# A change to a kernel

A Trainium2 kernel in raw Bass. Each change is traced through the code before it is run; then its result is given, and at the end why.

## The inputs

From the reference program:

~~~python
kernel_name = 'mk_audio_tower_d1_tok_audfeat512_r4_428c8b'
~~~

The reference program's inputs, by name, type and shape:

~~~text
x: float32 [16, 512, 128]
L0_tok_W0: float32 [128, 1024]
L0_tok_b0: float32 [128]
L0_tok_pos0: float32 [1, 127, 128]
L0_tok_W1: float32 [128, 2048]
L0_tok_b1: float32 [128]
L0_tok_pos1: float32 [1, 63, 128]
L0_tok_W2: float32 [128, 4096]
L0_tok_b2: float32 [128]
L0_tok_pos2: float32 [1, 31, 128]
L0_tok_scale_emb: float32 [3, 128]
L0_attn_w_qkv: float32 [384, 128]
L0_attn_w_agg: float32 [128, 128]
L0_attn_b_agg: float32 [128]
L0_ffn_expert_weights: float32 [1024, 2]
L0_ffn_expert_indices: int32 [1024, 2]
L0_ffn_w1: float32 [8, 128, 512]
L0_ffn_w2: float32 [8, 512, 128]
~~~

## The kernel

This version passes the check below. Parts that the changes do not touch are left out, as marked.

~~~python
from contextlib import ExitStack
import concourse.bass as bass
from concourse import mybir
F32 = mybir.dt.float32
F32R = mybir.dt.float32r
I32 = mybir.dt.int32
U32 = mybir.dt.uint32
ALU = mybir.AluOpType
ACT = mybir.ActivationFunctionType
AX_X = mybir.AxisListType.X
P = 128
BATCH, CTX = 16, 512
PATCHES = (8, 16, 32)
N_SCALE = tuple((CTX - p) // (p // 2) + 1 for p in PATCHES)
N_AT = (0, N_SCALE[0], N_SCALE[0] + N_SCALE[1])
N = sum(N_SCALE)
N0 = 104
N1 = N - N0
TILE_N = (N0, N1)
NE = N + 1
NB = -(-N // 32)
TAPS = sum(PATCHES)
TAP_AT = (0, PATCHES[0], PATCHES[0] + PATCHES[1])
GROUP = 8
GROUPS = BATCH // GROUP
HEADS, DH = 8, 16
HALF = HEADS // 2
EPS = 1e-5
PHASES = 4
T_FFN, TOP_K, EXPERTS, FFN = 1024, 2, 8, 512
FC = FFN // P
N_TILES = T_FFN * TOP_K // P + EXPERTS - 1
FFN_B = -(-T_FFN // N)
FJ = 2 * FFN_B
COLS = FJ * TOP_K
def ffn_rows(b, t):
    return max(0, min(TILE_N[t], T_FFN - N * b - N0 * t))
FFN_TILES = [(b, t) for b in range(FFN_B) for t in range(2) if ffn_rows(b, t)]
def table(b, t):
    return FFN_B * t + b
ROW = 132
ID, WEIGHT = P, P + 1
NO_TOKEN = 4096.0
E0 = 7
ROUND_TILES = (3, 3, 3, 3, 3, 3, 3, 2)
ROUNDS = len(ROUND_TILES)
ROUND = max(ROUND_TILES)
TILES_BEFORE = [sum(ROUND_TILES[:n]) for n in range(ROUNDS + 1)]
assert TILES_BEFORE[-1] == N_TILES
WT_PARTS = ((0, 4), (4, 8), (8, 16), (16, 24), (24, 32), (32, 40), (40, 48), (48, 56))
X_SUBS = (2, 2)
X_PARTS = (tuple((0, 0, ph, ph + 1) for ph in range(PHASES))
           + tuple((g, sub, ph, ph + 2) for g, sub in ((0, 1), (1, 0), (1, 1)) for ph in (0, 2)))
def unit(scale, g, b0, nb):
    return scale, g, ((0, N_SCALE[scale], b0, nb),)
UNITS = (unit(0, 0, 0, 4), unit(1, 0, 0, 4), unit(2, 0, 0, 8), unit(0, 0, 4, 4), unit(1, 0, 4, 4),
         unit(0, 1, 0, 4), unit(1, 1, 0, 8), unit(2, 1, 0, 8), unit(0, 1, 4, 4))
FIRST = 3
UNIT_AT = {0: 0, 1: 127, 2: 190}
PLAN = {-2: (0, 3, 11, 0, 0, 0), -1: (0, 4, 6, 0, 12, 12), 0: (16, 8, 0, 0, 7, 8), 1: (0, 5, 4, 0, 9, 6), 2: (0, 5, 5, 0, 9, 5),
        3: (0, 4, 5, 0, 16, 10), 4: (0, 8, 8, 0, 14, 6), 5: (0, 8, 8, 0, 12, 6), 6: (0, 5, 4, 0, 9, 6)}
PLACES = 6
MAX_ROW = (1, 3)
FIRST_ZEROS = 13
LAST_ZEROS = (3, 3)
FIRSTS = (0, 2, 1, 0)
SECOND = (2, 1, 0, 1)
C_IDENT, C_TRI, C_ONES, C_IOTA = 0, P, 2 * P, 3 * P
C_THR = C_IOTA + COLS * EXPERTS
C_LT = C_THR + P
C_TILE = C_LT + 64
C_IDS = C_TILE + N_TILES * EXPERTS
C_SEL = C_IDS + COLS
C_FREE = C_SEL + 2 * P
C_END = C_FREE + 1
def piece_cols(piece):
    return piece[1] * piece[3]
FIRST_TAPS = (0, 1, 4, 5, 2, 3, 6, 7)
def steps_of(u):
    scale, g, pieces = UNITS[u]
    if u == 0:
        return [(u, k, i, c) for k in range(3) for c in FIRST_TAPS for i in range(len(pieces))]
    ks = (0, 1, 2) if u < FIRST else (0, 2, 1)
    return [(u, k, i, c) for i in range(len(pieces)) for k in ks for c in range(PATCHES[scale])]
LEFT = [s for u in range(FIRST, len(UNITS)) for s in steps_of(u)]
def unit_ends():
    ends, at = {}, 0
    for c in sorted(PLAN):
        for half in range(2):
            much = sum(PLAN[c][3:] if half else PLAN[c][:3])
            for s in LEFT[at:at + much]:
                if s == steps_of(s[0])[-1]:
                    assert s is LEFT[at + much - 1], (c, half, s)
                    ends[(c, half)] = s[0]
            at += much
    assert at == len(LEFT), (at, len(LEFT))
    return ends
UNIT_ENDS = unit_ends()
def units_for(b):
    return 1 + max(u for u, (scale, g, pieces) in enumerate(UNITS)
                   if any(GROUP * g + p[2] <= b < GROUP * g + p[2] + p[3] for p in pieces))
def x_parts_for(g, piece, taps):
    first, n, b0, nb = piece
    size = GROUP // X_SUBS[g]
    subs = range(b0 // size, (b0 + nb - 1) // size + 1)
    phases = {c % PHASES for c in taps}
    return 1 + max(m for m, (gg, sub, p0, p1) in enumerate(X_PARTS)
                   if gg == g and sub in subs and phases & set(range(p0, p1)))
def build(nc, x0, x1, wt, pos, bias, wqkv, wagg, bagg, consts, ew, ei, w1, w2, z0, out):
    with ExitStack() as ctx:
        def sb(name, shape, dt=F32):
            return ctx.enter_context(nc.sbuf_tensor(name, shape, dt))
        def sem(name):
            return ctx.enter_context(nc.semaphore(name))
# ... lines 115 to 171 left out
        with nc.sbuf_tensor("counts", [P, 2, COLS, EXPERTS], F32) as counts, \
                nc.sbuf_tensor("onehot", [P, COLS, EXPERTS], F32) as onehot, \
                nc.sbuf_tensor("ahead0", [P, 16 + COLS, EXPERTS], F32) as ahead0, \
                nc.sbuf_tensor("ahead1", [P, 16 + COLS, EXPERTS], F32) as ahead1, \
                nc.sbuf_tensor("rank", [P, COLS, EXPERTS], F32) as rank, \
                nc.sbuf_tensor("cmp_t", [P, EXPERTS, 16], F32) as cmp_t, \
                nc.sbuf_tensor("te_t", [P, N_TILES, EXPERTS], F32) as te_t:
# ... lines 179 to 182 left out
        def x_shape(g):
            return [P, X_SUBS[g], PHASES, CTX // PHASES, GROUP // X_SUBS[g]]
        with nc.sbuf_tensor("x_raw0", x_shape(0), F32) as x_raw0, \
                nc.sbuf_tensor("x_hi0", x_shape(0), F32R) as x_hi0, \
                nc.sbuf_tensor("x_raw1", x_shape(1), F32) as x_raw1, \
                nc.sbuf_tensor("x_hi1", x_shape(1), F32R) as x_hi1, \
                nc.sbuf_tensor("w_raw", [P, TAPS, P], F32) as w_raw, \
                nc.sbuf_tensor("w_hi", [P, TAPS, P], F32R) as w_hi:
            pass
        with nc.sbuf_tensor("x_lo0", x_shape(0), F32R) as x_lo0, \
                nc.sbuf_tensor("x_gap0", x_shape(0), F32), \
                nc.sbuf_tensor("x_lo1", x_shape(1), F32R) as x_lo1, \
                nc.sbuf_tensor("x_gap1", x_shape(1), F32), \
                nc.sbuf_tensor("w_lo", [P, TAPS, P], F32R) as w_lo:
# ... lines 197 to 207 left out
        s_ps = ctx.enter_context(nc.psum_tensor("s_ps", [P, 4, 512], F32))
        m_ps = ctx.enter_context(nc.psum_tensor("m_ps", [P, 3, 512], F32))
        e_ps = ctx.enter_context(nc.psum_tensor("e_ps", [P, 512], F32))
        last_probs = w1_sb[:].rearrange("p e f -> p (e f)")[:, 0:2 * HALF * 2 * NE].rearrange(
            "p (b t u n) -> p b t u n", b=2, t=HALF, u=2)
        def q_hi(b):
            return pair_a[:, b % 2, :, 0]
        def k_a(b):
            return pair_a[:, b % 2, :, 1]
        def q_lo(b):
            return pair_b[:, b % 2, :, 1]
        def k_b(b):
            return pair_b[:, b % 2, :, 0]
        def qk_ps():
            return m_ps[:, 0, 0:2 * N].rearrange("p (w n) -> p w n", w=2)
        def agg_bank(b):
            return e_ps[:, 2 * P:4 * P] if b == BATCH - 2 else m_ps[:, 0, 2 * P:4 * P]
        def pair_of(banks):
            return m_ps[:, 1:3] if banks == 2 else s_ps[:, 2 * banks:2 * banks + 2]
        z_dram = nc.dram_tensor("z_slots", (N_TILES * P, ROW), F32, kind="Internal").ap()
# ... lines 228 to 235 left out
        zero_set, z_cleared = sem("zero_set"), sem("z_cleared")
# ... lines 237 to 251 left out
        max_half, max_placed, nmaxT_ready = sem("max_half"), sem("max_placed"), sem("nmaxT_ready")
        s2_done, probs_ready = sem("s2_done"), sem("probs_ready")
        pv_done, o_raw_ready, o_tok_ready = sem("pv_done"), sem("o_raw_ready"), sem("o_tok_ready")
        rden_ready, o_ready, oT_ready = sem("rden_ready"), sem("o_ready"), sem("oT_ready")
        agg_done, h1_ready = sem("agg_done"), sem("h1_ready")
        stored = [sem(f"stored{i}") for i in range(2)]
        route = sem("route")
        onehot_ready, counted, counts_ready, routed = (
            sem("onehot_ready"), sem("counted"), sem("counts_ready"), sem("routed"))
        stats2_ready, mv2_ready = sem("stats2_ready"), sem("mv2_ready")
        eps2_added, rstd2_ready, z2_ready = sem("eps2_added"), sem("rstd2_ready"), sem("z2_ready")
        z2_twice, idx_ready, slot_w_ready = sem("z2_twice"), sem("idx_ready"), sem("slot_w_ready")
        scattered = [sem(f"scattered{i}") for i in range(2)]
        zs_in, zs_turned, zsT_ready = sem("zs_in"), sem("zs_turned"), sem("zsT_ready")
        w1_ready, w2_ready, hid_done, hidT_ready = sem("w1_ready"), sem("w2_ready"), sem("hid_done"), sem("hidT_ready")
        y_done, y_ready = sem("y_done"), sem("y_ready")
        y_last_done, y_last = sem("y_last_done"), sem("y_last")
        y_out = [sem(f"y_out{i}") for i in range(2)]
        first_stored, pairs_ready = sem("first_stored"), sem("pairs_ready")
        block = ctx.enter_context(nc.Block())
        @block.sync
        def _(sp):
            def load_wt(n):
                lo, hi = WT_PARTS[n]
                sp.dma_start(w_raw[:, lo:hi], wt[:, lo:hi]).then_inc(wt_in[n], 16)
            def load_x(m):
                g, sub, p0, p1 = X_PARTS[m]
                sp.dma_start(x_raw[g][:, sub, p0:p1], x_of[g][:, sub, p0:p1]).then_inc(x_in[m], 16)
            load_x(0)
# ... lines 281 to 304 left out
            def load_experts(lo, hi):
                sp.wait_ge(tok_done, units_for(GROUP - 1))
                sp.dma_start(w1_sb[:, lo:hi], w1[lo:hi].rearrange("e h f -> h e f")).then_inc(w1_in, 16)
                sp.dma_start(w2_sb[:, lo:hi], w2[lo:hi].rearrange("e (c p) d -> p e c d", p=P)).then_inc(w2_in, 16)
            def place(b, pair, odd, u, parts):
                half = HALF * DH
                to, of = pair[odd:P:2, b % 2, u], qk[half * u:half * (u + 1), parts]
                sp.dma_start(to.bitcast(F32), of.bitcast(F32)).then_inc(qk_placed[b % 2], 16)
# ... lines 313 to 325 left out
            def store_h1k(b):
                sp.wait_ge(h1_ready, b + 1)
                sp.dma_start(out[b][0:N0, :], h1k[0:N0, b, 0, :]).then_inc(first_stored, 16)
                sp.dma_start(out[b][N0:N, :], h1k[0:N1, b, 1, :]).then_inc(first_stored, 16)
            def store_h1(b):
                sp.wait_ge(h1_ready, b + 1)
                if b == BATCH - 1:
                    for i in range(2):
                        sp.wait_ge(y_out[i], 16 * sum(ROUND_TILES[i::2]))
                sp.dma_start(out[b][0:N0, :], h1[0:N0, b % 2, 0, :]).then_inc(stored[b % 2], 16)
                if b == BATCH - 1:
                    return
                sp.dma_start(out[b][N0:N, :], h1[0:N1, b % 2, 1, :]).then_inc(stored[b % 2], 16)
            def load_zs(n):
                if n:
                    sp.wait_ge(zs_turned, n)
                    sp.wait_ge(idx_ready, n)
                    sp.wait_ge(slot_w_ready, n)
                sp.dma_start(zs[:, 0:ROUND_TILES[n], :],
                             z_dram[TILES_BEFORE[n] * P:TILES_BEFORE[n + 1] * P, :].rearrange("(i p) d -> p i d", p=P)
                             ).then_inc(zs_in, 16)
# ... lines 347 to 370 left out
        def _(pool):
# ... lines 372 to 384 left out
            def stage1(b):
                if b == 0:
                    pool.wait_ge(agg_in, 32)
                pool.wait_ge(mv_ready, b * 2 + 2)
                g.tensor_tensor(var_eps[:], mv[:, :, 1], eps_t[:], ALU.add).then_inc(eps_added, 1)
                pool.wait_ge(eps_added, b + 1)
                g.tensor_tensor(rstd[:], var_eps[:], mhalf_t[:], ALU.pow).then_inc(rstd_ready, 1)
            def keep_h(b):
                pool.wait_ge(z_ready, b * 2 + 2)
                if b > 3:
                    pool.wait_ge(h1_ready, b - 3)
                g.tensor_tensor(hb[:, b % 4], h_sb[:], bagg_sb[:].unsqueeze(1).to_broadcast([P, 2, P]),
                                ALU.add).then_inc(hb_ready, 1)
            def ffn_rstd(b):
                pool.wait_ge(mv2_ready, 2 * b + 2)
                g.tensor_tensor(var_eps2[:], mv2[:, :, 1], eps_t[:], ALU.add).then_inc(eps2_added, 1)
                pool.wait_ge(eps2_added, b + 1)
                g.tensor_tensor(rstd2[:], var_eps2[:], mhalf_t[:], ALU.pow).then_inc(rstd2_ready, 1)
# ... lines 403 to 415 left out
            def scatter(b, t, k):
                n, col = ffn_rows(b, t), table(b, t) * TOP_K + k
                g.indirect_dma_start(
                    z_dram, bass.IndirectOffsetOnAxis(ap=slot_u[0:n, col:col + 1], axis=0),
                    z2[0:n, b % 2, t, k, :], None).then_inc(scattered[b % 2], 16)
            def first_scores(b, blk):
                pool.wait_ge(s1_done, 2 * b + blk + 1)
            def second_scores(b, blk):
                pool.wait_ge(s2_done, 2 * b + blk + 1)
            def scatter_y(n, i):
                if not (0 <= n < ROUNDS and i < ROUND_TILES[n]):
                    return
                if n == ROUNDS - 1:
                    pool.wait_ge(y_last, i + 1)
                else:
                    pool.wait_ge(y_ready, TILES_BEFORE[n] + i + 1)
                if i == 0:
                    pool.wait_ge(idx_ready, n + 1)
                if i:
                    pool.wait_ge(y_out[n % 2], 16 * (sum(ROUND_TILES[n % 2:n:2]) + i))
                elif n:
                    pool.wait_ge(y_out[(n - 1) % 2], 16 * sum(ROUND_TILES[(n - 1) % 2:n:2]))
                else:
                    pool.wait_ge(first_stored, 32 * FFN_B)
# ... lines 440 to 442 left out
            def fetch_w1(n, lo, hi):
                if not 0 <= n < ROUNDS:
                    return
                for i in range(lo, min(hi, ROUND_TILES[n])):
                    e = pool.value_load(te_i[0:1, TILES_BEFORE[n] + i:TILES_BEFORE[n] + i + 1],
                                        min_val=0, max_val=EXPERTS - 1)
                    if n:
                        pool.wait_ge(hid_done, TILES_BEFORE[n - 1] + i + 1)
                    g.tensor_copy(w1_now[:, i, :],
                                  w1_sb[:, bass.ds(e, 1), :].rearrange("p a f -> p (a f)")).then_inc(w1_ready, 1)
            def fetch_w2(n):
                if not 0 <= n < ROUNDS:
                    return
                for i in range(ROUND_TILES[n]):
                    e = pool.value_load(te_i[0:1, TILES_BEFORE[n] + i:TILES_BEFORE[n] + i + 1],
                                        min_val=0, max_val=EXPERTS - 1)
                    if n:
                        pool.wait_ge(y_done, n)
                    g.tensor_copy(w2_now[:, i].rearrange("p c d -> p (c d)"),
                                  w2_sb[:, bass.ds(e, 1), :, :].rearrange("p a c d -> p (a c d)")).then_inc(w2_ready, 1)
# ... lines 463 to 513 left out
        def _(act):
            s = nc.scalar
            def h_copy(b):
                act.wait_ge(h_turned, b + 1)
                if b:
                    act.wait_ge(hb_ready, b)
                    act.wait_ge(z_ready, 2 * b)
                s.copy(h_sb[:], m_ps[:, 1, 0:2 * P].rearrange("p (t d) -> p t d", t=2)).then_inc(h_ready, 1)
            def zT_copy(b):
                act.wait_ge(z_turned, b + 1)
                s.copy(zT[:], m_ps[:, 2, 0:N]).then_inc(zT_ready, 1)
            def qk_high(b):
                act.wait_ge(qk_done, b + 1)
                if b:
                    act.wait_ge(qk_placed[(b - 1) % 2], 16 * PLACES * ((b - 1) // 2 + 1))
                s.copy(qk[:, 0:2, 0:N], qk_ps()).then_inc(qk_hi_ready, 1)
            def exps(b, blk):
                n = TILE_N[blk]
                act.wait_ge(s2_done, 2 * b + blk + 1)
                for f in range(2):
                    s.activation(probs[0:n, blk, 2 * f:2 * f + 2].rearrange("p t u n -> p t (u n)"),
                                 s_ps[0:n, 2 * f:2 * f + 2, 0:2 * NE], ACT.Exp,
                                 scale=DH ** -0.5).then_inc(probs_ready, 1)
            def half_nmaxT_copy(b):
                act.wait_ge(max_placed, b + 1)
                s.copy(nmaxT[0:64], e_ps[0:64, 0:NE]).then_inc(max_half, 1)
            def o_raw_copy(b):
                act.wait_ge(pv_done, b + 1)
                if b:
                    act.wait_ge(o_tok_ready, b)
                s.copy(o_raw[:].rearrange("p r j i -> p r (j i)")[:, :, 0:N],
                       m_ps[:, 0, 0:2 * N].rearrange("p (r n) -> p r n", r=2)).then_inc(o_raw_ready, 1)
            def weigh_y(n):
                if not 0 <= n < ROUNDS - 1:
                    return
                act.wait_ge(y_done, n + 1)
                if n >= 2:
                    act.wait_ge(y_out[n % 2], 16 * sum(ROUND_TILES[n % 2:n:2]))
                act.wait_ge(slot_w_ready, n + 1)
                for i in range(ROUND_TILES[n]):
                    at = TILES_BEFORE[n] + i
                    s.activation(y_sb[:, n % 2, i, :], e_ps[:, i * P:(i + 1) * P], ACT.Copy,
                                 scale=slot_w[:, at:at + 1]).then_inc(y_ready, 1)
            def last_y(i):
                n, at = ROUNDS - 1, TILES_BEFORE[ROUNDS - 1] + i
                act.wait_ge(y_last_done, i + 1)
                if i == 0:
                    act.wait_ge(y_out[n % 2], 16 * sum(ROUND_TILES[n % 2:n:2]))
                    act.wait_ge(slot_w_ready, n + 1)
                s.activation(y_sb[:, n % 2, i, :], e_ps[:, i * P:(i + 1) * P], ACT.Copy,
                             scale=slot_w[:, at:at + 1]).then_inc(y_last, 1)
            def last_exps(b):
                act.wait_ge(w1_ready, N_TILES)
                for i, (banks, f, blk) in enumerate(zip(SECOND, (0, 0, 1, 1), (0, 1, 0, 1))):
                    n = TILE_N[blk]
                    if i == 2:
                        o_raw_copy(b - 1)
                    act.wait_ge(s2_done, 2 * b + i + 1)
                    s.activation(last_probs[0:n, blk, 2 * f:2 * f + 2].rearrange("p t u n -> p t (u n)"),
                                 pair_of(banks)[0:n, :, 0:2 * NE], ACT.Exp, scale=DH ** -0.5).then_inc(probs_ready, 1)
            def gelu(n, i):
                if not (0 <= n < ROUNDS and i < ROUND_TILES[n]):
                    return
                act.wait_ge(hid_done, TILES_BEFORE[n] + i + 1)
                s.activation(hidT[:, i].rearrange("p c s -> p (c s)"), e_ps[:] if i % 2 else m_ps[:, 1, :],
                             ACT.Gelu).then_inc(hidT_ready, 1)
            def load_table(func):
                s.activation(warm[func][:], c_sb[:, C_ONES:C_ONES + 1], func)
            def hi_w(n):
                lo, hi = WT_PARTS[n]
                act.wait_ge(wt_in[n], 16)
                s.copy(w_hi[:, lo:hi], w_raw[:, lo:hi]).then_inc(w_hi_ready, 1)
            def hi_x(m):
                g, sub, p0, p1 = X_PARTS[m]
                act.wait_ge(x_in[m], 16)
                s.copy(x_hi[g][:, sub, p0:p1], x_raw[g][:, sub, p0:p1]).then_inc(x_hi_ready, 1)
            def counts_copy():
                act.wait_ge(counted, 2)
                s.copy(counts[:].rearrange("p a c e -> p (a c e)"),
                       s_ps[:, 3, 0:2 * COLS * EXPERTS]).then_inc(counts_ready, 1)
# ... lines 594 to 610 left out
            counts_copy()
            act.wait_ge(consts_in, 16)
            load_table(ACT.Exp)
            act.wait_ge(pads_set, 1)
            for c in range(-2, BATCH):
                n = c - E0
# ... lines 617 to 653 left out
                if n == ROUNDS - 1:
                    last_y(1)
            act.wait_ge(h1_ready, BATCH + 1)
            for i in range(2):
                act.wait_ge(y_out[i], 16 * sum(ROUND_TILES[i::2]))
            s.dma_start(out[BATCH - 1][N0:N, :], h1[0:N1, (BATCH - 1) % 2, 1, :]).then_inc(stored[(BATCH - 1) % 2], 16)
        @block.vector
        def _(dve):
# ... lines 662 to 679 left out
            def lo_w(n):
                lo, hi = WT_PARTS[n]
                dve.wait_ge(w_hi_ready, n + 1)
                v.tensor_tensor(w_lo[:, lo:hi], w_raw[:, lo:hi], w_hi[:, lo:hi].bitcast(F32),
                                ALU.subtract).then_inc(w_lo_ready, 1)
            def lo_x(m):
                g, sub, p0, p1 = X_PARTS[m]
                dve.wait_ge(x_hi_ready, m + 1)
                v.tensor_tensor(x_lo[g][:, sub, p0:p1], x_raw[g][:, sub, p0:p1],
                                x_hi[g][:, sub, p0:p1].bitcast(F32), ALU.subtract).then_inc(x_lo_ready, 1)
            steps = [0]
            def link(ins):
                steps[0] += 1
                ins.then_inc(route, 1)
                dve.wait_ge(route, steps[0])
            def prepare_consts():
                dve.wait_ge(consts_in, 16)
                v.tensor_copy(ident_r[:], ident).then_inc(consts_r, 1)
            def prepare_comb():
                dve.wait_ge(small_in, 32)
                for i in range(3):
                    cs = comb[:, N_AT[i]:N_AT[i] + N_SCALE[i]]
                    v.tensor_scalar(cs, cs, bias_sb[:, i:i + 1], bias_sb[:, 3 + i:4 + i], ALU.add,
                                    ALU.add).then_inc(comb_ready, 1)
                for a in ahead:
                    v.memset(a[:, 0:16, :], 0.0).then_inc(comb_ready, 1)
                dve.wait_ge(comb_ready, 5)
            def route_onehot():
                dve.wait_ge(idx_in, 16)
                link(v.tensor_copy(ei_f[:], ei_sb[:].rearrange("p j k -> p (j k)")))
                v.tensor_tensor(onehot[:], ei_f[:].unsqueeze(2).to_broadcast([P, COLS, EXPERTS]),
                                c_sb[:, C_IOTA:C_IOTA + COLS * EXPERTS].rearrange("p (c e) -> p c e", e=EXPERTS),
                                ALU.is_equal).then_inc(onehot_ready, 1)
            def route_ahead():
                dve.wait_ge(counts_ready, 1)
                link(v.tensor_copy(ahead[0][:, 16:], counts[:, 0]))
                at = 0
                for d in (1, 2, 4, 8, 16):
                    link(v.tensor_tensor(ahead[1 - at][:, 16:], ahead[at][:, 16:],
                                         ahead[at][:, 16 - d:16 + COLS - d], ALU.add))
                    at = 1 - at
            def route_tiles():
                total = ahead[1][:, 15 + COLS, :]
                link(v.tensor_tensor(cmp_t[:], total.unsqueeze(2).to_broadcast([P, EXPERTS, 16]),
                                     c_sb[:, C_THR:C_THR + P].rearrange("p (e m) -> p e m", m=16), ALU.is_gt))
                link(v.tensor_reduce(tiles_e[:], cmp_t[:], AX_X, ALU.add))
                link(v.tensor_tensor(lt_t[:], tiles_e[:].unsqueeze(1).to_broadcast([P, EXPERTS, EXPERTS]),
                                     c_sb[:, C_LT:C_LT + 64].rearrange("p (e f) -> p e f", f=EXPERTS), ALU.mult))
                link(v.tensor_reduce(base_e[:], lt_t[:], AX_X, ALU.add))
            def route_ends():
                link(v.tensor_tensor(end_e[:], base_e[:], tiles_e[:], ALU.add))
                link(v.tensor_scalar(base_s[:], base_e[:], float(P), None, ALU.mult))
            def route_pairs():
                dve.wait_ge(ew_in, 16)
                ids = c_sb[:, C_IDS:C_IDS + COLS].rearrange("p (j k) -> p j k", k=TOP_K)
                e = ei_f[:].rearrange("p (j k) -> p j k", k=TOP_K)
                v.tensor_copy(ids_t[:], ids)
                link(v.tensor_tensor(same[:], e[:, :, 0], e[:, :, 1], ALU.is_equal))
                v.tensor_scalar(same_id[:], same[:], NO_TOKEN, None, ALU.mult)
                link(v.tensor_tensor(same_w[:], same[:], ew_sb[:, :, 1], ALU.mult))
                v.tensor_tensor(ew_sb[:, :, 0], ew_sb[:, :, 0], same_w[:], ALU.add)
                link(v.tensor_tensor(ew_sb[:, :, 1], ew_sb[:, :, 1], same_w[:], ALU.subtract))
                v.tensor_tensor(ids_t[:, :, 1], ids_t[:, :, 1], same_id[:], ALU.add).then_inc(pairs_ready, 1)
# ... lines 743 to 753 left out
            def late_h_copy(b):
                dve.wait_ge(h_turned, b + 1)
                dve.wait_ge(hb_ready, b)
                v.tensor_copy(h_sb[:], m_ps[:, 1, 0:2 * P].rearrange("p (t d) -> p t d", t=2)).then_inc(h_ready, 1)
            def ln_stats(b):
                dve.wait_ge(h_ready, b + 1)
                for t in range(2):
                    v.bn_stats(stats[:, t, :], h_sb[:, t, :]).then_inc(stats_ready, 1)
                dve.wait_ge(stats_ready, b * 2 + 2)
                for t in range(2):
                    v.bn_aggr(mv[:, t, :], stats[:, t, :]).then_inc(mv_ready, 1)
            def ln_z(b):
                dve.wait_ge(rstd_ready, b + 1)
                for t in range(2):
                    v.tensor_scalar(z_sb[:, t, :], h_sb[:, t, :], mv[:, t, 0:1], rstd[:, t:t + 1],
                                    ALU.subtract, ALU.mult).then_inc(z_ready, 1)
            def set_units():
                dve.wait_ge(pads_set, 1)
                for u in range(2):
                    v.tensor_copy(pair_b[:, :, u, 0, 0:N],
                                  c_sb[:, C_SEL + P * u:C_SEL + P * u + 1].unsqueeze(1).to_broadcast([P, 2, N])
                                  ).then_inc(units_set, 1)
            def qk_low(b):
                dve.wait_ge(qk_hi_ready, b + 1)
                if b:
                    dve.wait_ge(qk_placed[(b - 1) % 2], 16 * PLACES * ((b - 1) // 2 + 1))
                v.tensor_tensor(qk[:, 2:4, 0:N], qk_ps(), qk[:, 0:2, 0:N].bitcast(F32),
                                ALU.subtract).then_inc(qk_lo_ready, 1)
            def v_copy(b):
                dve.wait_ge(v_done, b + 1)
                if b < 2:
                    dve.wait_ge(pads_set, 2)
                v.tensor_copy(v_aug[:, b % 2, :, :, 0:DH],
                              m_ps[:, 0, 0:2 * P].rearrange("p (t h d) -> p t h d", t=2, h=HEADS)).then_inc(v_ready, 1)
            def maxima(b, blk):
                n = TILE_N[blk]
                dve.wait_ge(s1_done, 2 * b + blk + 1)
                for f in range(2):
                    src = s_ps[0:n, 2 * f:2 * f + 2, 0:2 * NE].rearrange("p t (u n) -> p t u n", u=2)[:, :, :, 0:N]
                    v.tensor_reduce(nmax[0:n, blk, 2 * f:2 * f + 2, MAX_ROW[0]:MAX_ROW[1] + 1:2], src, AX_X, ALU.max,
                                    negate=True).then_inc(max_ready, 1)
            def last_maxima(b):
                for i, (banks, f, blk) in enumerate(zip(FIRSTS, (0, 0, 1, 1), (0, 1, 0, 1))):
                    n = TILE_N[blk]
                    dve.wait_ge(s1_done, 2 * b + i + 1)
                    src = pair_of(banks)[0:n, :, 0:2 * NE].rearrange("p t (u n) -> p t u n", u=2)[:, :, :, 0:N]
                    v.tensor_reduce(nmax[0:n, blk, 2 * f:2 * f + 2, MAX_ROW[0]:MAX_ROW[1] + 1:2], src, AX_X, ALU.max,
                                    negate=True).then_inc(max_ready, 1)
            def take_max(b):
                dve.wait_ge(max_placed, b + 1)
                dve.wait_ge(qk_placed[b % 2], 16 * PLACES * (b // 2 + 1))
                v.tensor_tensor(q_max[:, :, 0:N], q_lo(b)[:, :, 0:N].bitcast(F32),
                                m_ps[:, 2, 0:N].unsqueeze(1).to_broadcast([P, 2, N]), ALU.add).then_inc(max_in, 1)
            def nmaxT_copy(b):
                dve.wait_ge(max_placed, b + 2)
                v.tensor_copy(nmaxT[64:P], e_ps[64:P, 0:NE]).then_inc(nmaxT_ready, 1)
            def turn(b):
                dve.wait_ge(o_raw_ready, b + 1)
                v.transpose(o_tok[:].rearrange("p r j i -> p (r j i)"),
                            o_raw[:].rearrange("p r j i -> p (r j i)")).then_inc(o_tok_ready, 1)
            def norm(b):
                dve.wait_ge(o_tok_ready, b + 1)
                v.reciprocal(rden[:], o_tok[:, :, :, DH]).then_inc(rden_ready, 1)
                dve.wait_ge(rden_ready, b + 1)
                v.tensor_tensor(o_sb[:].rearrange("p j r d -> p r j d"), o_tok[:, :, :, 0:DH],
                                rden[:].unsqueeze(3).to_broadcast([P, 2, NB, DH]), ALU.mult).then_inc(o_ready, 1)
                dve.wait_ge(o_ready, b + 1)
                if b:
                    dve.wait_ge(agg_done, b)
                v.transpose(o_T[:], o_sb[:].rearrange("p j r d -> p (j r d)")).then_inc(oT_ready, 1)
            def residual(b):
                dve.wait_ge(agg_done, b + 1)
                dve.wait_ge(hb_ready, b + 1)
                if b < FFN_B:
                    dst = h1k[:, b]
                else:
                    dst = h1[:, b % 2]
                    if b - 2 >= FFN_B:
                        dve.wait_ge(stored[b % 2], 32 * ((b - FFN_B) // 2))
                if b < BATCH - 2:
                    dve.wait_ge(v_done, b + 3)
                v.tensor_tensor(dst, agg_bank(b).rearrange("p (t d) -> p t d", t=2), hb[:, b % 4], ALU.add).then_inc(h1_ready, 1)
            def last_pads(b):
                dve.wait_ge(o_raw_ready, b)
                dve.wait_ge(probs_ready, 4 * b + 1)
                v.memset(m_ps[:, 0:2, N:32 * NB], 1.0).then_inc(pads_set, 1)
            def last_norm(b):
                for r in range(2):
                    dve.wait_ge(pv_done, b + 1 + r)
                    v.transpose(o_tok[:, r].rearrange("p j i -> p (j i)"), m_ps[:, r, 0:32 * NB]).then_inc(o_tok_ready, 1)
                    dve.wait_ge(o_tok_ready, b + 1 + r)
                    v.reciprocal(rden[:, r], o_tok[:, r, :, DH]).then_inc(rden_ready, 1)
                    dve.wait_ge(rden_ready, b + 1 + r)
                    v.tensor_tensor(o_sb[:, :, r, :], o_tok[:, r, :, 0:DH],
                                    rden[:, r].unsqueeze(2).to_broadcast([P, NB, DH]), ALU.mult).then_inc(o_ready, 1)
                dve.wait_ge(o_ready, b + 2)
                dve.wait_ge(agg_done, b)
                v.transpose(o_T[:], o_sb[:].rearrange("p j r d -> p (j r d)")).then_inc(oT_ready, 1)
            def last_residual(b):
                dve.wait_ge(stored[b % 2], 32 * ((b - FFN_B) // 2))
                for t in range(2):
                    n = TILE_N[t]
                    dve.wait_ge(agg_done, b + 1 + t)
                    v.tensor_tensor(h1[0:n, b % 2, t, :], s_ps[0:n, t, 0:P], hb[0:n, b % 4, t, :],
                                    ALU.add).then_inc(h1_ready, 1)
            def ffn_stats(b):
                dve.wait_ge(h1_ready, b + 1)
                for t in range(2):
                    v.bn_stats(stats2[:, t, :], h1k[:, b, t, :]).then_inc(stats2_ready, 1)
                dve.wait_ge(stats2_ready, 2 * b + 2)
                for t in range(2):
                    v.bn_aggr(mv2[:, t, :], stats2[:, t, :]).then_inc(mv2_ready, 1)
            def ffn_z(b):
                dve.wait_ge(rstd2_ready, b + 1)
                if b >= 2:
                    dve.wait_ge(scattered[b % 2], 16 * TOP_K * 2 * (b // 2))
                for t in range(2):
                    v.tensor_scalar(z2[:, b % 2, t, 0, 0:P], h1k[:, b, t, :], mv2[:, t, 0:1], rstd2[:, t:t + 1],
                                    ALU.subtract, ALU.mult).then_inc(z2_ready, 1)
            def zsT_evac(n):
                if not 0 <= n < ROUNDS:
                    return
                m = ROUND_TILES[n]
                dve.wait_ge(zs_turned, n + 1)
                v.tensor_copy(zsT[:, 0:m, :].rearrange("p i s -> p (i s)"), e_ps[:, 0:m * P]).then_inc(zsT_ready, 1)
                v.tensor_copy(slot_w[:, TILES_BEFORE[n]:TILES_BEFORE[n + 1]], zs[:, 0:m, WEIGHT]).then_inc(slot_w_ready, 1)
                v.tensor_scalar(idx_u[:, TILES_BEFORE[n]:TILES_BEFORE[n + 1]], zs[:, 0:m, ID], c_sb[:, C_FREE:C_FREE + 1], None,
                                ALU.min).then_inc(idx_ready, 1)
# ... lines 882 to 969 left out
        def _(pe):
            def tok(u, k, i, c):
# ... lines 972 to 996 left out
                if (u, k, i, c) == steps_of(u)[-1]:
                    mm.then_inc(tok_done, 1)
            def tok_waits(u, k, i, c):
                scale, g, pieces = UNITS[u]
                taps = (c,) if u == 0 else range(PATCHES[scale])
                if k == 0:
                    if i == 0 and u > FIRST:
                        pe.wait_ge(hT_ready, u)
                    pe.wait_ge(x_hi_ready, x_parts_for(g, pieces[i], taps))
                elif k == 1:
                    pe.wait_ge(x_lo_ready, x_parts_for(g, pieces[i], taps))
            def keep(much, done, count):
                if much:
                    pe.wait_ge(done, count)
                for _ in range(much):
                    pe.matmul(m_ps[:, 2, 0:P], zero[:], zero[:], start=True, stop=True)
            left = list(LEFT)
            def tok_some(much):
                for _ in range(much):
                    u, k, i, c = left.pop(0)
                    if c == 0:
                        tok_waits(u, k, i, c)
                    tok(u, k, i, c)
            def h_turn(b):
                pe.wait_ge(hT_ready, units_for(b))
                if b:
                    pe.wait_ge(h_ready, b)
                n = b - 2 - E0
                if 0 <= n < ROUNDS:
                    pe.wait_ge(hidT_ready, TILES_BEFORE[n] + (ROUND_TILES[n] - 1) // 2 * 2 + 1)
                h = hT[:, b // GROUP, b % GROUP]
                pe.transpose(m_ps[0:N0, 1, 0:P], h[:, 0:N0], ident)
                pe.transpose(m_ps[0:N1, 1, P:2 * P], h[:, N0:N], ident).then_inc(h_turned, 1)
            def z_turn(b):
                pe.wait_ge(z_ready, b * 2 + 2)
                pe.transpose(m_ps[:, 2, 0:N0], z_sb[0:N0, 0, :], ident[0:N0, 0:N0])
                pe.transpose(m_ps[:, 2, N0:N], z_sb[0:N1, 1, :], ident[0:N1, 0:N1]).then_inc(z_turned, 1)
            def project_qk(b):
                pe.wait_ge(zT_ready, b + 1)
                if b >= 2:
                    pe.wait_ge(o_raw_ready, b - 1)
                elif b == 1:
                    pe.wait_ge(v_ready, 1)
                for w in range(2):
                    mm = pe.matmul(m_ps[:, 0, w * N:(w + 1) * N], wqkv_sb[:, w, :], zT[:], start=True, stop=True)
                mm.then_inc(qk_done, 1)
            def project_v(b):
                pe.wait_ge(qk_lo_ready, b + 1)
                pe.matmul(m_ps[0:N0, 0, 0:P], zT[:, 0:N0], wqkv_sb[:, 2, :], start=True, stop=True)
                pe.matmul(m_ps[0:N1, 0, P:2 * P], zT[:, N0:N], wqkv_sb[:, 2, :], start=True,
                          stop=True).then_inc(v_done, 1)
            def four(dst, a, b, blk, u, start, stop, heads=range(HALF)):
                n = TILE_N[blk]
                for i, t in enumerate(heads):
                    rs = slice(32 * t, 32 * t + 32)
                    mm = pe.matmul(dst[0:n, i, u * NE:(u + 1) * NE], a[rs, u, N0 * blk:N0 * blk + n],
                                   b[rs, u, :], start=start, stop=stop)
                return mm
            def s1(b, blk):
                if blk == 0:
                    pe.wait_ge(qk_placed[b % 2], 16 * PLACES * (b // 2 + 1))
                    if b:
                        pe.wait_ge(probs_ready, 4 * b)
                    else:
                        pe.wait_ge(hT_ready, FIRST)
                        pe.wait_ge(counts_ready, 1)
                else:
                    pe.wait_ge(max_ready, 4 * b + 2)
                for u in range(2):
                    four(s_ps, q_hi(b), k_a(b), blk, u, True, False)
                    mm = four(s_ps, q_lo(b), k_b(b), blk, u, False, True)
                mm.then_inc(s1_done, 1)
            def s1_pair(b, i):
                f, blk = divmod(i, 2)
                if i == 0:
                    pe.wait_ge(qk_placed[b % 2], 16 * PLACES * (b // 2 + 1))
                    pe.wait_ge(probs_ready, 4 * b - 1)
                elif i == 1:
                    pe.wait_ge(h1_ready, b - 1)
                    pe.wait_ge(hidT_ready, N_TILES - 1)
                elif i == 2:
                    pe.wait_ge(probs_ready, 4 * b)
                else:
                    pe.wait_ge(max_ready, 4 * b + 1)
                heads, dst = range(2 * f, 2 * f + 2), pair_of(FIRSTS[i])
                for u in range(2):
                    four(dst, q_hi(b), k_a(b), blk, u, True, False, heads)
                    mm = four(dst, q_lo(b), k_b(b), blk, u, False, True, heads)
                mm.then_inc(s1_done, 1)
            def place_pair(b, f):
                pe.wait_ge(max_ready, 4 * b + 2 + 2 * f)
                if f == 0:
                    pe.wait_ge(y_last, ROUND_TILES[-1])
                for blk in range(2):
                    n = TILE_N[blk]
                    w = N0 if blk == 0 else NE - N0
                    mm = pe.matmul(e_ps[64 * f:64 * f + 64, N0 * blk:N0 * blk + w],
                                   nmax[0:n, blk, 2 * f:2 * f + 2].rearrange("p t r -> p (t r)").bitcast(F32),
                                   ident[0:n, 0:w], start=True, stop=True)
                mm.then_inc(max_placed, 1)
            def s2_pair_products(b, i):
                f, blk = divmod(i, 2)
                if i < 3:
                    pe.wait_ge(max_ready, 4 * b + 2 + i)
                else:
                    pe.wait_ge(probs_ready, 4 * b + 2)
                heads, dst = range(2 * f, 2 * f + 2), pair_of(SECOND[i])
                for u in range(2):
                    four(dst, k_a(b), q_hi(b), blk, u, u == 0, False, heads)
                    four(dst, k_b(b), q_lo(b), blk, u, False, False, heads)
            def s2_pair_maxima(b, i):
                f, blk = divmod(i, 2)
                n, dst = TILE_N[blk], pair_of(SECOND[i])
                if f:
                    pe.wait_ge(nmaxT_ready, 1)
                else:
                    pe.wait_ge(max_half, 1)
                pe.wait_ge(consts_r, 2)
                for u in range(2):
                    for t in range(2):
                        rs = slice(32 * (2 * f + t), 32 * (2 * f + t) + 32)
                        mm = pe.matmul(dst[0:n, t, u * NE:(u + 1) * NE], sel_r[rs, u, 0:n], nmaxT[rs, :],
                                       start=False, stop=(u == 1))
                mm.then_inc(s2_done, 1)
            def place_max(b):
                pe.wait_ge(max_ready, b * 4 + 4)
                pe.wait_ge(zT_ready, b + 2)
                for blk in range(2):
                    n = TILE_N[blk]
                    w = N0 if blk == 0 else NE - N0
                    mm = pe.matmul(m_ps[:, 2, N0 * blk:N0 * blk + w], nmax[0:n, blk].rearrange("p t r -> p (t r)"),
                                   ident_r[0:n, 0:w], start=True, stop=True)
                mm.then_inc(max_placed, 1)
            def s2(b, blk):
                if blk == 0:
                    pe.wait_ge(max_ready, 4 * b + 4)
                else:
                    pe.wait_ge(probs_ready, 4 * b + 2)
                for u in range(2):
                    four(s_ps, k_a(b), q_hi(b), blk, u, u == 0, False)
                pe.wait_ge(max_in, b + 1)
                for u in range(2):
                    mm = four(s_ps, k_b(b), q_max, blk, u, False, u == 1)
                mm.then_inc(s2_done, 1)
            def pv(b, rs=range(2)):
                pe.wait_ge(probs_ready, b * 4 + 4)
                pe.wait_ge(v_ready, b + 2)
                if b:
                    pe.wait_ge(h1_ready, b)
                for r in rs:
                    for blk in range(2):
                        n = TILE_N[blk]
                        for t in range(HALF):
                            mm = pe.matmul(m_ps[32 * t:32 * t + 32, 0, r * N:(r + 1) * N],
                                           v_aug[0:n, b % 2, blk, HALF * r + t, :],
                                           probs[0:n, blk, t, r, 0:N], start=(blk == 0), stop=(blk == 1))
                if rs[-1] == 1:
                    mm.then_inc(pv_done, 1)
            def last_pv(b, blk):
                pe.wait_ge(probs_ready, b * 4 + 3 + blk)
                if blk == 0:
                    pe.wait_ge(v_ready, b + 1)
                    pe.wait_ge(pads_set, 3)
                n = TILE_N[blk]
                for r in range(2):
                    for t in range(HALF):
                        mm = pe.matmul(m_ps[32 * t:32 * t + 32, r, 0:N], v_aug[0:n, b % 2, blk, HALF * r + t, :],
                                       last_probs[0:n, blk, t, r, 0:N], start=(blk == 0), stop=(blk == 1))
                    if blk:
                        mm.then_inc(pv_done, 1)
            def aggregate(b):
                pe.wait_ge(oT_ready, b + 1)
                bank = agg_bank(b)
                if b + 1 < BATCH - 1:
                    pe.wait_ge(qk_lo_ready, b + 3)
                else:
                    pe.wait_ge(max_half, 1)
                    pe.wait_ge(nmaxT_ready, 1)
                pe.matmul(bank[0:N0, 0:P], o_T[:, 0:N0], wagg_sb[:], start=True, stop=True)
                pe.matmul(bank[0:N1, P:2 * P], o_T[:, N0:N], wagg_sb[:], start=True, stop=True).then_inc(agg_done, 1)
            def last_aggregate(b):
                pe.wait_ge(oT_ready, b + 1)
                pe.wait_ge(probs_ready, 4 * b + 4)
                pe.matmul(s_ps[0:N0, 0, 0:P], o_T[:, 0:N0], wagg_sb[:], start=True, stop=True).then_inc(agg_done, 1)
                pe.matmul(s_ps[0:N1, 1, 0:P], o_T[:, N0:N], wagg_sb[:], start=True, stop=True).then_inc(agg_done, 1)
            def zs_turn(n):
                if not 0 <= n < ROUNDS:
                    return
                pe.wait_ge(zs_in, 16 * (n + 1))
                if n:
                    pe.wait_ge(hidT_ready, TILES_BEFORE[n - 1] + 2)
                else:
                    pe.wait_ge(hT_ready, len(UNITS))
                    pe.wait_ge(w2_in, 16 * EXPERTS // 2)
                for i in range(ROUND_TILES[n]):
                    mm = pe.transpose(e_ps[:, i * P:(i + 1) * P], zs[:, i, 0:P], ident)
                mm.then_inc(zs_turned, 1)
            def hidden(n, i):
                if not (0 <= n < ROUNDS and i < ROUND_TILES[n]):
# ... lines 1196 to 1198 left out
                if i == 0:
                    pe.wait_ge(h_ready, min(E0 + n + 2, BATCH))
                elif i == 1:
                    if n:
                        pe.wait_ge(y_ready, TILES_BEFORE[n])
                else:
                    pe.wait_ge(hidT_ready, TILES_BEFORE[n] + i - 1)
                for c in range(FC):
                    mm = pe.matmul((e_ps if i % 2 else m_ps[:, 1])[:, c * P:(c + 1) * P],
                                   w1_now[:, i, c * P:(c + 1) * P], zsT[:, i, :], start=True, stop=True)
                mm.then_inc(hid_done, 1)
            def down(n, lo, hi):
                if not 0 <= n < ROUNDS:
                    return
                for i in range(lo, min(hi, ROUND_TILES[n])):
                    pe.wait_ge(w2_ready, TILES_BEFORE[n] + i + 1)
                    if i == 0:
                        pe.wait_ge(hidT_ready, TILES_BEFORE[n + 1])
                        pe.wait_ge(zsT_ready, min(n + 2, ROUNDS))
                    elif n == ROUNDS - 1:
                        pe.wait_ge(y_last, i)
                    for c in range(FC):
                        mm = pe.matmul(e_ps[:, i * P:(i + 1) * P], hidT[:, i, c, :],
                                       w2_now[:, i, c, :],
                                       start=(c == 0), stop=(c == FC - 1))
                    if n == ROUNDS - 1:
                        mm.then_inc(y_last_done, 1)
                    elif i == ROUND_TILES[n] - 1:
                        mm.then_inc(y_done, 1)
            pe.wait_ge(zero_set, 1)
            for _ in range(FIRST_ZEROS):
                pe.matmul(e_ps[:, 0:P], zero[:], zero[:], start=True, stop=True)
            for u in range(FIRST):
                for s in steps_of(u):
                    if s[3] == 0 or u == 0:
                        tok_waits(*s)
                        if u == 2 and s[1:3] == (2, 0):
                            pe.wait_ge(consts_in, 16)
                            pe.wait_ge(onehot_ready, 1)
                            oh, cols = onehot[:].rearrange("p c e -> p (c e)"), COLS * EXPERTS
                            for i, at in enumerate((C_ONES, C_TRI)):
                                pe.matmul(s_ps[:, 3, i * cols:(i + 1) * cols], c_sb[:, at:at + P], oh,
                                          start=True, stop=True).then_inc(counted, 1)
                    tok(*s)
            pe.wait_ge(consts_r, 1)
            pe.wait_ge(psum_set, 1)
            pe.wait_ge(wqkv_in, 16)
            pe.wait_ge(agg_in, 32)
            def last_cycle(b):
                s1_pair(b, 0)
                s1_pair(b, 1)
                down(ROUNDS - 1, 1, ROUND)
                s1_pair(b, 2)
                pv(b - 1, range(0, 1))
                s1_pair(b, 3)
                place_pair(b, 0)
                s2_pair_products(b, 0)
                s2_pair_maxima(b, 0)
                pv(b - 1, range(1, 2))
                s2_pair_products(b, 1)
                s2_pair_maxima(b, 1)
                place_pair(b, 1)
                s2_pair_products(b, 2)
                s2_pair_maxima(b, 2)
                s2_pair_products(b, 3)
                s2_pair_maxima(b, 3)
                keep(LAST_ZEROS[0], probs_ready, 4 * b + 1)
                last_pv(b, 0)
                last_pv(b, 1)
                aggregate(b - 1)
                keep(LAST_ZEROS[1], probs_ready, 4 * b + 4)
                last_aggregate(b)
            for c in range(-2, BATCH):
                if c == BATCH - 1:
                    last_cycle(c)
                    continue
                n = c - E0
                here, ahead1, ahead2, behind = 0 <= c < BATCH, 0 <= c + 1 < BATCH, c + 2 < BATCH, c - 1 >= 0
                p0, p1, p2, pm, p3, p4 = PLAN.get(c, (0, 0, 0, 0, 0, 0))
# ... lines 1278 to 1281 left out
                if behind:
                    pv(c - 1)
                tok_some(p0)
                if here:
# ... lines 1286 to 1296 left out
                tok_some(p1)
                if here:
                    place_max(c)
                tok_some(p2)
                if n >= 0:
                    zs_turn(n + 1)
                tok_some(pm)
                if here:
                    s2(c, 0)
                if ahead2 and n >= 0:
                    h_turn(c + 2)
                tok_some(p3)
                down(n, 0, 1 if n == ROUNDS - 1 else 2)
                if here:
                    s2(c, 1)
                if behind:
                    aggregate(c - 1)
                if ahead1:
                    project_v(c + 1)
                if n < ROUNDS - 1:
                    down(n, 2, ROUND)
                tok_some(p4)
                if n >= 0:
                    hidden(n + 1, 0)
def constants(np):
# ... lines 1322 to 1325 left out
    c[:, C_IOTA:C_IOTA + COLS * EXPERTS] = np.tile(np.arange(EXPERTS), COLS)
    c[:, C_THR:C_THR + P] = np.tile(np.arange(16) * P, EXPERTS)
# ... lines 1328 to 1338 left out
def by_table(np, a, rest):
    out = np.full((P, FJ, TOP_K), rest, a.dtype)
    for b, t in FFN_TILES:
        n, at = ffn_rows(b, t), N * b + N0 * t
        out[0:n, table(b, t)] = a[at:at + n]
    return out
def free_slots(np):
    rows = np.zeros((N_TILES * P, ROW), np.float32)
    rows[:, ID] = NO_TOKEN
    return rows
def kernel(**inputs):
# ... lines 1350 to 1374 left out
    aps = [nc.dram_tensor(k, v.shape, mybir.dt.from_np(v.dtype), kind="ExternalInput").ap() for k, v in arrays.items()]
    out = nc.dram_tensor("out", (BATCH, N, P), F32, kind="ExternalOutput").ap()
# ... lines 1377 to 1380 left out
~~~

## The check

Each version is built for the chip and then run in the instruction-level simulator with its race detector on. The run must end, and the outputs must be finite and agree with the reference within bounds. A version can fail by a data race, a semaphore race, a deadlock, NaN or inf, wrong values, a read of memory that it has not written, or a refusal by the build. The simulator fills memory that was never written with NaN and refuses most reads of bytes that still belong to an earlier tile.

## Change 1, to the kernel above

~~~diff
--- before.py
+++ after.py
@@ -63,8 +63,8 @@
 MAX_ROW = (1, 3)
 FIRST_ZEROS = 13
 LAST_ZEROS = (3, 3)
-FIRSTS = (0, 2, 1, 0)
-SECOND = (2, 1, 0, 1)
+FIRSTS = (0, 1, 2, 0)
+SECOND = (1, 2, 0, 1)
 C_IDENT, C_TRI, C_ONES, C_IOTA = 0, P, 2 * P, 3 * P
 C_THR = C_IOTA + COLS * EXPERTS
 C_LT = C_THR + P
@@ -835,7 +835,7 @@
                 v.tensor_tensor(dst, agg_bank(b).rearrange("p (t d) -> p t d", t=2), hb[:, b % 4], ALU.add).then_inc(h1_ready, 1)
             def last_pads(b):
                 dve.wait_ge(o_raw_ready, b)
-                dve.wait_ge(probs_ready, 4 * b + 1)
+                dve.wait_ge(probs_ready, 4 * b + 2)
                 v.memset(m_ps[:, 0:2, N:32 * NB], 1.0).then_inc(pads_set, 1)
             def last_norm(b):
                 for r in range(2):
@@ -1072,10 +1072,10 @@
                     pe.wait_ge(qk_placed[b % 2], 16 * PLACES * (b // 2 + 1))
                     pe.wait_ge(probs_ready, 4 * b - 1)
                 elif i == 1:
+                    pe.wait_ge(probs_ready, 4 * b)
+                elif i == 2:
                     pe.wait_ge(h1_ready, b - 1)
                     pe.wait_ge(hidT_ready, N_TILES - 1)
-                elif i == 2:
-                    pe.wait_ge(probs_ready, 4 * b)
                 else:
                     pe.wait_ge(max_ready, 4 * b + 1)
                 heads, dst = range(2 * f, 2 * f + 2), pair_of(FIRSTS[i])
@@ -1099,7 +1099,7 @@
                 if i < 3:
                     pe.wait_ge(max_ready, 4 * b + 2 + i)
                 else:
-                    pe.wait_ge(probs_ready, 4 * b + 2)
+                    pe.wait_ge(probs_ready, 4 * b + 1)
                 heads, dst = range(2 * f, 2 * f + 2), pair_of(SECOND[i])
                 for u in range(2):
                     four(dst, k_a(b), q_hi(b), blk, u, u == 0, False, heads)
@@ -1245,18 +1245,16 @@
             pe.wait_ge(wqkv_in, 16)
             pe.wait_ge(agg_in, 32)
             def last_cycle(b):
-                s1_pair(b, 0)
-                s1_pair(b, 1)
-                down(ROUNDS - 1, 1, ROUND)
-                s1_pair(b, 2)
+                for i in range(3):
+                    s1_pair(b, i)
                 pv(b - 1, range(0, 1))
                 s1_pair(b, 3)
                 place_pair(b, 0)
                 s2_pair_products(b, 0)
                 s2_pair_maxima(b, 0)
-                pv(b - 1, range(1, 2))
                 s2_pair_products(b, 1)
                 s2_pair_maxima(b, 1)
+                pv(b - 1, range(1, 2))
                 place_pair(b, 1)
                 s2_pair_products(b, 2)
                 s2_pair_maxima(b, 2)
@@ -1306,7 +1304,7 @@
                 if ahead2 and n >= 0:
                     h_turn(c + 2)
                 tok_some(p3)
-                down(n, 0, 1 if n == ROUNDS - 1 else 2)
+                down(n, 0, 2)
                 if here:
                     s2(c, 1)
                 if behind:
~~~

### Trace

1. Hunks in order.
 - `FIRSTS`/`SECOND`: the last batch's PSUM pairs become (0,1,2,0) and (1,2,0,1). `pair_of(0)` is `s_ps` banks 0-1, `pair_of(1)` is `s_ps` banks 2-3, `pair_of(2)` is `m_ps` banks 1-2.
 - `last_pads`: the `probs_ready` count goes from 4b+1 to 4b+2.
 - `s1_pair`: the waits of i=1 and i=2 swap.
 - `s2_pair_products`: i=3 waits on 4b+1 instead of 4b+2.
 - `last_cycle`: `down(ROUNDS-1, 1, ROUND)` leaves, and `pv(b-1, range(1,2))` moves behind s2 pair 1.
 - Cycle loop: `down(n, 0, 2)` also for n=7, touching `e_ps`, `y_last`, `y_last_done`.

2. First scores, b=15. N = 127+63+31 = 221, NE = 222.
 - i=0 writes `s_ps` 0-1 after `probs_ready` 59. `exps(14,1)` with f=0 raises that count when its read of these banks is complete.
 - i=1 writes `s_ps` 2-3 after 60, the f=1 read. Closed.
 - i=2 writes `m_ps` 1-2 after `h1_ready` 14 and `hidT_ready` 22. `gelu(7,0)`, tile 21, is the last gelu read of `m_ps` bank 1 and gives count 22. For bank 2, `s2(14,0)` has waited for `max_in` 15, and `qk_placed` for batch 15 follows from `zT_ready` 16 through the projection. Closed.
 - i=3 reuses `s_ps` 0-1 after `max_ready` 61, the end of `last_maxima` i=0. Closed. `last_maxima` uses the same `FIRSTS` tuple, so reader and writer agree.

3. Second scores against first maxima.
 - i=0 takes `s_ps` 2-3, read by maxima i=1. The wait is `max_ready` 62. Closed.
 - i=1 takes `m_ps` 1-2, read by maxima i=2. The wait is 63. Closed.
 - i=2 takes `s_ps` 0-1, read by maxima i=3. The wait is 64. Closed.
 - i=3 takes `s_ps` 2-3 again, read by `last_exps` i=0, which raises 61. The changed wait `4 * b + 1` is 61. Closed.
 - `last_exps` waits `s2_done` 31, 32, 33, 34 and walks the same `SECOND`.

4. Does the moved `pv(14, range(1,2))` hang ACT? ACT runs exps i=0, exps i=1, then `o_raw_copy(14)`, which needs `pv_done` 15. PE issues that `pv` after pair 1 and needs only `probs_ready` 60, `v_ready` 16 and `h1_ready` 14. PE's later i=3 needs only 61, already raised before `o_raw_copy`. There is no cycle. The `pv` writes `m_ps` bank 0, while exps i=1 reads banks 1-2, so no bank is shared.

5. `last_pads` writes `m_ps[:, 0:2, N:32*NB]`, banks 0 and 1. Bank 0 is free after `o_raw_ready` 15. Bank 1 was read by exps i=1, count 62, and the new wait is 62. `last_pv` then writes banks 0-1 after `probs_ready` 63 and `pads_set` 3. Closed.

6. The other PE writer of the moved pair is `keep`: `pe.matmul(m_ps[:, 2, 0:P], zero[:], zero[:], ...)`. It is called as `keep(LAST_ZEROS[0], probs_ready, 4 * b + 1)`, three matmuls after count 61. Is bank 2 free at 61? `SECOND[1]` is now 2, so exps i=1 reads `m_ps[0:117, 1:3, 0:444]`, bank 2 columns 0-127 among them, and finishes at 62. Count 61 covers only exps i=0, which reads `s_ps` 2-3.

7. Can an earlier PE wait supply 62? After pair 1 PE waits as follows.
 - `pv`: `probs_ready` 60, `v_ready`, `h1_ready` 14.
 - `place_pair(15,1)`: `max_ready` 64.
 - Products 2: 64. Maxima 2 and 3: `nmaxT_ready` 1 and `consts_r` 2.
 - Products 3: 61, where the former code had 62. That former wait stood ahead of `keep`, and the hunk removes it.
 - `last_pv` with 63 comes only after `keep`.

 The one indirect route is `nmaxT_ready`: `nmaxT_copy` waits only for `max_placed` 17, raised by PE. DVE could inherit exps i=1 only if `turn(14)` or `last_pads` stood before `nmaxT_copy`. The DVE calling order is left out. The printed waits give no order between exps i=1 and `keep`.

8. What would the overlap be? PE writes and ScalarE reads the same bank, partitions and columns. The PSUM page of the Trainium skill says any TensorE write with a ScalarE read on one bank and quadrant at the same time collides, and asks for a semaphore guard. PE has pair 2, pair 3 and a `pv` to issue first, so the distance in time is probably large, but elapsed time is not an order. The keep matmuls write zeros, which would also spoil the scores under a late read.

9. `down(7, 0, 2)` in cycle 14. i=0 waits `w2_ready` 22, `hidT_ready` 23 and `zsT_ready` 8. i=1 waits `w2_ready` 23 and `y_last` 1. `y_last` 1 comes from `last_y(0)`, which waits `y_last_done` 1, raised by i=0. PE now stands there before `s2(14,1)`. If ACT placed `last_y(0)` behind `exps(14,1)`, which needs `s2_done` 30, the two would wait on each other. The ACT cycle is left out apart from `last_y(1)` at its end, so this stays open but unproved. `fetch_w2(7)` copies both tiles in one loop, so `w2_ready` 23 brings no new dependence.

10. `e_ps` under the moved tile: `y_last` 1 orders the ACT read of tile 0 before the write of tile 1, and `hidT_ready` 23 frees the bank of `gelu(7,1)`. `place_pair(15,0)` still waits `y_last` 2 before writing `e_ps`. Closed.

11. Tail: `last_aggregate` writes `s_ps` banks 0 and 1 after `probs_ready` 64, past every exps. The second `keep` also waits 64. `aggregate(14)` writes `e_ps` after both nmaxT copies. Closed.

12. Weighing. Every retargeted pair has a matching count except the zero matmuls of step 6, whose 61 fits the old reader of `m_ps` bank 2 and not the new one; the masking wait of 62 has gone. The expected first failure is an unordered PE write against an ACT read in `m_ps` bank 2. The hang of step 9 depends on unprinted ACT order and ranks below it. A DVE order that carries count 62 into `nmaxT_ready` is the remaining way to a pass.

Verdict before the run: it fails with a data race (chance of passing: 23 in 100).

### Result

The version failed with a data race.

~~~text
PsumBankConflict: PSUM bank conflict (core 0): PE WRITE(m_ps) and the earlier Activation READ(m_ps) both use PSUM bank 6, partitions 0-31, and nothing orders them: the earlier instruction is Activation instruction #202 and engine PE is only synchronized with Activation instructions through #201.
Prior Instruction I-1891 : ACT Activation wait:S[s2_done]>=32 out=[dt.float32@w1_sb_set+1776:[[4096, 117], [1, 888]]] in=[dt.float32@m_ps_set+512:[[1536, 117], [512, 2], [1, 444]], 0, 0.25, 0] func=ActivationFunctionType.Exp  update:S[probs_ready]++1
Current Instruction I-5393 :  PE Matmult wait:S[probs_ready]>=61 out=[dt.float32@m_ps_set+1024:[[1536, 128], [1, 128]]] in=[dt.float32@zero_set:[[128, 128], [1, 128]], dt.float32@zero_set:[[128, 128], [1, 128]]] start_tensor_calc=True stop_tensor_calc=True tile_size=(128, 128) tile_position=(0, 0) 
~~~

## Trying a fix

Step 6 found this fault. Bank 6 is `m_ps` bank 2; the Activation read waiting for `s2_done` 32 is `last_exps` i=1, and the PE Matmult waiting for `probs_ready` 61 is `keep`'s first zero matmul. It needs 62, leaving the wait of products i=3 as changed.

~~~diff
--- before.py
+++ after.py
@@ -1261,5 +1261,5 @@
                 s2_pair_products(b, 3)
                 s2_pair_maxima(b, 3)
-                keep(LAST_ZEROS[0], probs_ready, 4 * b + 1)
+                keep(LAST_ZEROS[0], probs_ready, 4 * b + 2)
                 last_pv(b, 0)
                 last_pv(b, 1)
~~~

Count 62 is raised when exps i=1 has finished its read, so the zero matmuls come after it. No cycle arises: that exps needs only `s2_done` 32, issued earlier by PE, and `last_pv` waits for 63 next anyway. The second `keep` waits for 64. What remains is a later fault hidden by this one, in the tail or in unprinted lines; the recounted tail waits make that unlikely. Chance of passing: 90 in 100.

The patched version passed the check.

The run confirms that with count 62 the check finds no fault; the patched version was not run on a chip. The patch cures the fault and keeps the lowered wait of products i=3. Setting products i=3 back to `4 * b + 2` would also order them, at the cost of that changed line. "needs only `s2_done` 32" leaves out `w1_ready` 23, which `last_exps` awaits first; the exps behind count 61 passed it already.

## Why change 1 failed

The deciding rule, from the Trainium skill's PSUM page, is that a TensorE write and a ScalarE read of one bank and quadrant must be ordered. Before the change `SECOND` began with 2, so the zero matmuls' own count covered the `m_ps` read. The page says a chip raises `PSUM_COLLISION` and colliding reads mostly return wrong data. PE issues other work first, so an actual overlap may be rare, but nothing excludes it.

The trace in hindsight. Steps 6 and 7 decided it, and both hold. The message settles step 7's doubt about the left-out DVE order: `nmaxT_ready` did not carry exps i=1 to PE. Step 9's possible hang rested on the left-out ACT cycle. The patched version passes with the wait on `y_last` 1 still in `down(7, 0, 2)`, so that hang does not occur.

To carry over. When a change permutes which PSUM banks successive reads use, recompute the wait count of every access to those banks by another engine, including dummy zero matmuls that the diff leaves untouched, and see whether a lowered neighbouring wait had been covering them.
